# A change to a kernel

A Trainium2 kernel in raw Bass for eight cores. Each change is traced through the code before it is run; then its result is given, and at the end why.

## The inputs

From the reference program:

~~~python
kernel_name = 'mk_conv_seq_d2_conv_nchw512_594d44'
~~~

The reference program's inputs, by name, type and shape, before any split over the cores:

~~~text
x: float32 [8, 512, 32, 32]
L0_conv_w_qkv: float32 [1536, 512]
L0_conv_w_proj: float32 [512, 512]
L0_conv_gamma: float32 [512]
L0_conv_beta: float32 [512]
L1_conv_norm_w: float32 [512]
L1_conv_norm_b: float32 [512]
L1_conv_qkv_w: float32 [1536, 512]
L1_conv_qkv_b: float32 [1536]
L1_conv_proj_w: float32 [512, 512]
L1_conv_proj_b: float32 [512]
~~~

## The kernel

This version passes the check below. Parts that the changes do not touch are left out, as marked.

~~~python
import math
from contextlib import ExitStack
import concourse.bass as bass
import concourse.mybir as mybir
import numpy as np
F32 = mybir.dt.float32
F16 = mybir.dt.float16
ALU = mybir.AluOpType
ACT = mybir.ActivationFunctionType
AX = mybir.AxisListType
CORES = 8
LAYERS = 2
P = 128
HALF = 64
COLS = 512
GROUP = 64
EPS = 1e-5
WEIGHT_SCALE = 16.0
# ... lines 19 to 22 left out
OPEN_MAX_SLOTS = (0, 4)
# ... lines 24 to 27 left out
TURN_SLOTS = (None, (14, 16), (13, 15), (10, 11))
V_SLOTS = ((16, 25), (16, 30), (18, 30))
LAST_V_SLOTS = (0, 5)
HELD = ((0, 1), (1, 1), (2, 0))
HELD_SLOTS = (14, 28)
# ... lines 33 to 42 stand in the diff
X1_BIAS_SLOTS = {11: 0, 13: 1, 15: 2, 17: 3}
SUM_SLOTS = {2: 0, 3: 1, 5: 2, 7: 3}
LAST_SUM_SLOTS = {29: (0,), 30: (1,), 31: (2, 3)}
OPEN_WEIGHT_ACTS = {6: 0, 8: 1, 11: 2, 13: 3}
OPEN_WEIGHT_MAXIMA = {3: 0, 8: 1, 9: 2, 10: 3}
# ... lines 48 to 62 left out
def build_program():
    C, N = 512, 1024
    CT = C // P
    PAIRS = CT
    MT = N // P
    NH = N // COLS
    QT = COLS // P
    PW = 3 * P
    ATT = PAIRS * SLOTS
    UNITS = ATT // MT
    RING = 4
    EXP_SCALE = float(HALF) ** -0.5 / WEIGHT_SCALE ** 2
    UNSCALE = 1.0 / WEIGHT_SCALE ** 2
    SHIFT_BONUS = math.log(HEADROOM) / EXP_SCALE / SHIFT_UNIT
    VW, VL = 136, 72
    assert (MT, NH, 2 * NH * MT) == (8, 2, SLOTS)
# ... lines 79 to 84 left out
    items = []
    for L in range(LAYERS):
        items += [("v", L, 0, 1)]
        for p in range(PAIRS):
            if p < PAIRS - 1:
                items += [("qk", L, p + 1, k) for k in range(4)]
            else:
                items += [("v", L, p, 1)]
            if p:
                items += [("turn", L, p - 1, half) for half in range(NH)]
            if p < PAIRS - 1:
                items += [("v", L, p + 1, half) for half in range(2 if p < PAIRS - 2 else 1)]
        items += [("turn", L, PAIRS - 1, half) for half in range(NH)]
    INDEX = {item: n for n, item in enumerate(items)}
    PROJ_INDEX = {it: n for n, it in enumerate(PROJ_ORDER)}
    ACT_READ = {it: n + 1 for n, it in enumerate(i for i in ACT_READS if i[0] != "turn")}
    DVE_READ = {it: n + 1 for n, it in enumerate(i for i in DVE_READS if i[0] in ("cross", "square"))}
# ... lines 102 to 106 left out
    for L in range(LAYERS):
# ... lines 108 to 169 left out
    SIDE = [side_slots(p) for p in range(PAIRS)]
# ... lines 171 to 181 left out
    OPEN_ACT = [{it: n for n, it in enumerate(acts)} for acts in open_acts]
    open_lows = [(Q0, 0), (K0, 0), (K1, 0)]
    open_rests = [(K0, 1), (Q0, 1), (K1, 1), (Q1, 0), (Q1, 1), "v"]
    OPEN_REST = {it: n for n, it in enumerate(open_rests)}
    ACTS, LOWS, RESTS = len(open_acts[0]), len(open_lows), len(open_rests)
    WEIGHTS = {(*at, t): (name, k) for at, name, slots in WEIGHT_SETS for k, t in enumerate(slots)}
    in_time = [((QKV, 0, p), k) for p in range(2) for k in range(CT)] + [WEIGHTS[at] for at in sorted(WEIGHTS)]
    W_DONE = {it: n + 1 for n, it in enumerate(in_time)}
    LOWS_AT = {(*at, *place): (name, k) for (at, name, _), places in zip(WEIGHT_SETS, LOW_SLOTS)
               for k, place in enumerate(places)}
    assert [LOWS_AT[at] for at in sorted(LOWS_AT)] == in_time[2 * CT:]
    with ExitStack() as ctx:
        def sb(name, shape, dt):
            return ctx.enter_context(nc.sbuf_tensor(name, shape, dt))
        def bank(name):
            return ctx.enter_context(nc.psum_tensor(name, [P, COLS], F32))
        def sem(name):
            return ctx.enter_context(nc.semaphore(name))
        w_hi = sb("w_hi", [P, CT, 4 * C], F16)
        w_lo = sb("w_lo", [P, CT, 4 * C], F16)
# ... lines 202 to 204 left out
        x_hi = sb("x_hi", [P, CT, N], F16)
        x_lo = sb("x_lo", [P, CT, N], F16)
        q_a = sb("q_a", [P, 2, 2, N], F16)
        q_b = sb("q_b", [P, 2, 2, N], F16)
        k_a = sb("k_a", [P, 2, 2, N], F16)
        k_b = sb("k_b", [P, 2, 2, N], F16)
        v = sb("v", [P, 2, MT, 2, VW], F16)
        p_f32 = sb("p_f32", [P, RING, 2 * COLS], F32)
        p_hi = sb("p_hi", [P, 2, MT, COLS], F16)
        p_lo = sb("p_lo", [P, 2, MT, COLS], F16)
# ... lines 215 to 217 left out
        o_hi = sb("o_hi", [P, CT, N], F16)
        o_lo = sb("o_lo", [P, CT, N], F16)
        o_hi_f32, o_lo_f32 = (t[:, :, :].rearrange("p c n -> p (c n)").bitcast(F32) for t in (o_hi, o_lo))
        open_whole = {it: o_hi_f32[:, n * COLS:(n + 1) * COLS] for n, it in enumerate((Q0, Q1, K0, K1))}
# ... lines 222 to 225 left out
        group_mean = sb("group_mean", [P, P], F32)
        params = sb("params", [P, 8 * CT], F32)
        no_bias = sb("no_bias", [P, 1], F32)
        qkv_bias, proj_bias = params[:, 0:3 * CT], params[:, 3 * CT:4 * CT]
        gain = (params[:, 4 * CT:5 * CT], params[:, 6 * CT:7 * CT])
        offset = (params[:, 5 * CT:6 * CT], params[:, 7 * CT:8 * CT])
        maxes = sb("maxes", [P, 2, 2, MT], F32)
        shift_rows = sb("shift_rows", [MT, 3, P], F16)
        recip = sb("recip", [P, 2, QT], F32)
        x_sums = sb("x_sums", [P, 2, CT], F32)
        late = sb("late", [P, NH, 7, CT], F32)
        early = sb("early", [P, 5, CT], F32)
# ... lines 238 to 244 stand in the diff
        norm_b = [sb(f"norm_b{n}", [P, CT], F32) for n in range(2)]
        norm_a_unscaled = sb("norm_a_unscaled", [P, CT], F32)
        res_bias = sb("res_bias", [P, CT], F32)
        minus_half = sb("minus_half", [P, CT], F32)
        s_bank = [bank("s_bank0"), bank("s_bank1")]
        o_bank = [bank("o_bank0"), bank("o_bank1")]
        m_bank = [bank("m_bank0"), bank("m_bank1"), o_bank[1]]
        g_bank = [bank("g_bank0"), bank("g_bank1")]
        open_bank = [{Q0: o_bank[0], Q1: o_bank[1], K0: g_bank[0], K1: g_bank[1], "v": s_bank[1]},
                     {Q0: o_bank[0], Q1: s_bank[1], K0: g_bank[0], K1: g_bank[1], "v": o_bank[1]}]
        x_loaded = [[sem(f"x_loaded{nh}_{k}") for k in range(CT)] for nh in range(NH)]
        w_loaded = [sem(f"w_loaded{k}") for k in range(CT)]
# ... lines 257 to 262 stand in the diff
        open_made, open_act, open_low, open_rest = sem("open_made"), sem("open_act"), sem("open_low"), sem("open_rest")
        g_made, g_high, g_free = sem("g_made"), sem("g_high"), sem("g_free")
        proj_made, act_read, dve_read = sem("proj_made"), sem("act_read"), sem("dve_read")
        q_copied = [sem(f"q_copied{h}") for h in range(2)]
        k_copied = [sem(f"k_copied{h}") for h in range(2)]
        max_made, max_read = sem("max_made"), sem("max_read")
        rows_joined = sem("rows_joined")
        shift_placed = [sem("shift_placed0"), sem("shift_placed1")]
        late_shift_placed = sem("late_shift_placed")
        s_made, p_made, p_rest, p_rest_last = sem("s_made"), sem("p_made"), sem("p_rest"), sem("p_rest_last")
        o_made, o_recip, o_read = sem("o_made"), sem("o_recip"), sem("o_read")
        links = sem("links")
        x1_made, h_made, x1_biased = sem("x1_made"), sem("h_made"), sem("x1_biased")
        h_made_act = sem("h_made_act")
        x_squared, x_summed = sem("x_squared"), sem("x_summed")
        early_ready, early_made, late_ready, late_made = (sem(name) for name in ("early_ready", "early_made", "late_ready",
                                                                                 "late_made"))
        var_ready = [sem(f"var_ready{n}") for n in range(2)]
        rstd_ready = [sem(f"rstd_ready{n}") for n in range(2)]
        norm_ready = sem("norm_ready")
        out_ready, stored = sem("out_ready"), sem("stored")
# ... lines 284 to 288 left out
        def sums_bank(u):
            return o_bank[u == UNITS - 1]
        def half_cols(nh):
            return slice(nh * COLS, (nh + 1) * COLS)
# ... lines 293 to 296 left out
        def proj_bank(L, ot, nh):
            first = INDEX[("turn", L, PAIRS - 1, 1)] % 2
            if nh:
                return (m_bank[0:2] + s_bank)[ot]
# ... lines 301 to 312 left out
        def bias(L, column, rows=slice(0, P)):
            return qkv_bias[rows, column:column + 1] if L else no_bias[rows, :]
# ... lines 315 to 326 left out
        def _(sp):
# ... lines 328 to 331 left out
            def place_shift(L, p, h, part=None):
# ... lines 333 to 335 left out
                if part is not None:
                    t0, t1, slot = part * QT, (part + 1) * QT, 2 * part
                row = q_b[r:r + 1, p % 2, h, t0 * P:t1 * P].rearrange("o (a n) -> o a n", a=t1 - t0)
                done = late_shift_placed if part == 1 else shift_placed[h]
                sp.dma_start(row, shift_rows[0:t1 - t0, slot, :]).then_inc(done, 16)
            def open_layer(L):
                for what, h in ((K1, 0), (K1, 1), (Q1, 0), (Q1, 1)):
                    sp.wait_ge(open_act, L * ACTS + OPEN_ACT[L][("high", what, h)] + 1)
# ... lines 344 to 346 left out
            def load_x(k, nh):
                sp.dma_start(x_f32[:, k, half_cols(nh)], x[k * P:(k + 1) * P, half_cols(nh)]).then_inc(x_loaded[nh][k], 16)
# ... lines 349 to 394 left out
            for n, (ot, nh) in enumerate(PROJ_ORDER):
                sp.wait_ge(out_ready, n + 1)
                sp.dma_start(out[ot * P:(ot + 1) * P, half_cols(nh)], y[:, ot, half_cols(nh)]).then_inc(stored, 16)
            sp.wait_ge(stored, 16 * CT * NH)
        @block.gpsimd
        def _(pool):
            steps = [0]
            def step(ins):
                steps[0] += 1
                ins.then_inc(const_step, 1)
                pool.wait_ge(const_step, steps[0])
            step(pool.memset(no_bias[:, :], 0.0))
            step(pool.memset(ident[:, :], 0.0))
            step(pool.affine_select(out=ident[:, :], in_=ident[:, :], compare_op=ALU.not_equal, fill=1.0, base=0,
                                    pattern=[[-1, P]], channel_multiplier=1))
            step(pool.memset(row_max, 0.0))
            step(pool.memset(group_mean[:, :], 0.0))
# ... lines 412 to 417 stand in the diff
                    r = shift_row(h)
                    step(pool.memset(k_b[own(1 - h), st, h, :], 0.0))
                    step(pool.memset(k_b[r:r + 1, st, h, :], SHIFT_UNIT))
                    step(pool.memset(q_b[own(1 - h), st, h, :], 0.0))
                step(pool.memset(v[:, st, :, :, HALF:HALF + 1], 1.0))
                pool.engine_nop().then_inc(const_ready, 1)
            def low_parts(L):
                for j in range(POOL_RESTS):
                    u, mt = (2 * j) // MT, (2 * j) % MT
                    pool.wait_ge(p_made, L * ATT + 2 * j + 2)
                    pool.tensor_tensor(p_lo[:, u % 2, mt:mt + 2, :],
                                       p_f32[:, j % RING, :].rearrange("p (t n) -> p t n", t=2),
                                       p_hi[:, u % 2, mt:mt + 2, :], ALU.subtract).then_inc(p_rest, 1)
            def open_layer(L):
                for n, it in enumerate(open_rests):
                    what = it if it == "v" else it[0]
                    if n:
                        pool.wait_ge(open_rest, L * RESTS + n)
                    pool.wait_ge(open_act, L * ACTS + max(OPEN_ACT[L][("whole", what)],
                                                          OPEN_ACT[L][("high", "v") if it == "v" else ("high", *it)]) + 1)
                    if it == "v":
                        ins = pool.tensor_tensor(v[:, 0, 0:QT, :, VL:VL + HALF],
                                                 open_whole["v"].rearrange("p (m h d) -> p m h d", m=QT, h=2),
                                                 v[:, 0, 0:QT, :, 0:HALF], ALU.subtract)
                    else:
                        (which, nh), h = open_part(what), it[1]
                        upper, lower, rows = ((q_a, q_b, own(h)), (k_a, k_a, own(1 - h)))[which]
                        ins = pool.tensor_tensor(lower[rows, 0, h, half_cols(nh)], open_whole[what][own(h), :],
                                                 upper[own(h), 0, h, half_cols(nh)], ALU.subtract)
                    ins.then_inc(open_rest, 1)
                pool.wait_ge(open_rest, (L + 1) * RESTS)
            def root(n):
                pool.wait_ge(var_ready[n], 1)
# ... lines 451 to 457 stand in the diff
            open_layer(0)
            low_parts(0)
            for n in range(2):
                root(n)
            for k in range(CT):
                x_rest(k)
# ... lines 464 to 467 left out
        def _(pe):
            def qkv_terms(p, which, k, cols):
                wh, wl = w_hi[:, k, qkv_cols(p, which)], w_lo[:, k, qkv_cols(p, which)]
                return [(wh, x_hi[:, k, cols]), (wh, x_lo[:, k, cols]), (wl, x_hi[:, k, cols])]
# ... lines 472 to 477 left out
            def proj_terms(ot, nh, c0, c1):
                cols, terms = half_cols(nh), []
                for c in range(c0, c1):
                    wh, wl = w_hi[:, c, proj_cols(ot)], w_lo[:, c, proj_cols(ot)]
                    terms += [(wh, o_hi[:, c, cols]), (wh, o_lo[:, c, cols]), (wl, o_hi[:, c, cols])]
                return terms
            def claim(item):
                n = INDEX[item]
                if n >= 2:
                    pe.wait_ge(*free(items[n - 2]))
            def products(item, k0=0, k1=None):
                what, L, a, b = item
                g = bank_of(item)
                areas = [g[:, :]]
                if what == "qk":
                    terms = [t for k in range(CT) for t in qkv_terms(a, b // 2, k, half_cols(b % 2))]
                elif what == "v":
# ... lines 495 to 504 left out
            def maximum(item):
                what, L, p, h, *rest = item
# ... lines 507 to 509 left out
                m = m_bank[MAX_BANK[n]]
                if what == "shift":
# ... lines 512 to 524 left out
            def proj_read(L, ot, nh):
                if L:
                    pe.wait_ge(out_ready, PROJ_INDEX[ot, nh] + 1)
                else:
                    pe.wait_ge(act_read, ACT_READ["y", ot, nh])
            def turn(L, p, half):
# ... lines 531 to 534 left out
                pe.wait_ge(o_read, L * UNITS + 4 * p + 3 + half)
# ... lines 536 to 539 left out
            def scores(L, T):
# ... lines 541 to 561 left out
                pe.matmul(s[:, :], k_b[:, st, h, keys], q_b[:, st, h, half_cols(nh)], start=False, stop=True)\
                    .then_inc(s_made, 1)
            def weighted_sum(L, u, q):
                p, h, buf = u // 4, (u // 2) % 2, u % 2
                st, o, U = p % 2, sums_bank(u), L * UNITS + u
                if q == 0:
                    pe.wait_ge(p_rest, L * POOL_RESTS + (MT // 2) * (u + 1))
                    if u:
                        pe.wait_ge(o_read, U)
# ... lines 571 to 583 left out
            def last_sum(L, mt):
                p, u = PAIRS - 1, UNITS - 1
# ... lines 586 to 592 left out
                for q in range(QT):
# ... lines 594 to 599 left out
                    ins = pe.matmul(o[:, c:c + HALF + 1], lo, v[:, st, mt, h, 0:HALF + 1], start=False, stop=last,
                                    skip_group_check=True)
                if mt == MT - 1:
                    ins.then_inc(o_made, 1)
            def open_products(L, it, k):
                which, nh = open_part(it)
                terms = qkv_terms(0, which, k, half_cols(nh))
                for n, term in enumerate(terms):
# ... lines 608 to 611 left out
            def open_layer(L):
                for k in range(CT):
                    pe.wait_ge(w_low, W_DONE[(QKV, L, 0), k])
                    pe.wait_ge(*x_split(L, k, 0))
                    if k == 0 and L:
                        pe.wait_ge(o_read, L * UNITS)
# ... lines 618 to 623 stand in the diff
                    for k in range(run):
                        last = pe.matmul(open_bank[L]["v"][:, j * P:(j + 1) * P], *terms[j * run + k], start=(k == 0),
                                         stop=(k == run - 1))
                    if j == QT - 1:
                        last.then_inc(open_made, 1)
# ... lines 629 to 642 left out
                else:
                    for j in range(QT):
                        first_values(j)
                    pe.wait_ge(x1_made, len(X1_ORDER))
# ... lines 647 to 663 left out
                rest = range(2 * QT, 2 * MT - OPEN_MAX_SLOTS[1])
                for n in rest:
                    maximum(("max", L, 0, 0, *OPEN_MAXIMA[1][n - 2 * QT]))
                    a = size // 2 + (n - rest.start) * (size // 2) // len(rest)
                    products(("v", L, 0, 1), a, size // 2 + (n + 1 - rest.start) * (size // 2) // len(rest))
            def attend(L):
                for p in range(PAIRS):
                    maxes, side, _ = SIDE[p]
                    for t in range(SLOTS):
# ... lines 673 to 684 left out
                        if p and t in TURN_SLOTS[p]:
                            turn(L, p - 1, TURN_SLOTS[p].index(t))
                        if p == PAIRS - 1 and t == LATE_TURN_SLOT:
                            turn(L, p, 0)
                        for it, k0, k1 in side[t]:
# ... lines 690 to 693 left out
                            if it[0] == "held":
                                if it[1:] == HELD[0] and k0 == 0:
                                    pe.wait_ge(w_low, W_DONE[(PROJ, L), CT - 1])
                                    pe.wait_ge(*free(("turn", L, PAIRS - 2, 1)))
# ... lines 698 to 703 left out
                        if p == PAIRS - 1:
                            for q in LATE_SUM_SLOTS.get(t, ()):
                                weighted_sum(L, UNITS - 2, q)
# ... lines 707 to 709 left out
            def close(L):
# ... lines 711 to 717 left out
                pe.wait_ge(*free(("turn", L, PAIRS - 1, 0)))
                project(L, 2, 0, part, whole)
                project(L, 3, 0, 0, whole)
                turn(L, PAIRS - 1, 1)
# ... lines 722 to 726 left out
                for n, (ot, nh) in enumerate(PROJ_ORDER[2:]):
                    if n == 1:
                        pe.wait_ge(*free(("turn", L, PAIRS - 1, 1)))
                    project(L, ot, nh, part if nh else 0, whole)
            def early_means():
                pe.wait_ge(early_ready, 1)
                pe.wait_ge(o_read, UNITS)
# ... lines 734 to 748 stand in the diff
        @block.scalar
        def _(act):
            def weights_high(name, k):
                target, source = weight_parts(name, k, w_hi)
                act.activation(target, source, ACT.Copy, scale=WEIGHT_SCALE).then_inc(w_high, 1)
# ... lines 754 to 762 left out
            def open_layer(L):
                for n, (what, it, *h) in enumerate(open_acts[L]):
# ... lines 765 to 768 left out
                    if it == "v":
                        target = open_whole["v"] if what == "whole" else v[:, 0, 0:QT, :, 0:HALF]
                        if what == "high":
# ... lines 772 to 774 left out
                        ins = act.activation(target, source, ACT.Copy)
                    else:
                        which, nh = open_part(it)
                        rows = own(h[0]) if h else slice(0, P) if it == Q1 else own(1)
                        target = (q_a, k_a)[which][rows, 0, h[0], half_cols(nh)] if h else open_whole[it][rows, :]
                        ins = act.activation(target, source[rows, :], ACT.Identity, bias=bias(L, which * CT, rows))
                    ins.then_inc(open_act, 1)
                evict(("v", L, 0, 1))
            def evict(item):
                what, L, a, b = item
                act.wait_ge(g_made, INDEX[item] + 1)
                g, cols = bank_of(item), half_cols(b % 2)
                if what == "qk":
                    which, st = b // 2, a % 2
                    for h in range(2):
                        last = act.activation((q_a, k_a)[which][own(h), st, h, cols], g[own(h), :], ACT.Identity,
                                              bias=bias(L, which * CT + a, own(h)))
                    last.then_inc(g_high, 1)
                elif what == "v":
                    act.activation(v[:, a % 2, 4 * b:4 * b + 4, :, 0:HALF],
                                   g[:, :].rearrange("p (m h d) -> p m h d", m=4, h=2), ACT.Copy).then_inc(g_high, 1)
                elif what == "turn":
                    act.activation(o_hi[:, a, cols], g[:, :], ACT.Identity, bias=bias(L, 2 * CT + a)).then_inc(g_high, 1)
            def exps(L, T):
                u, j, G = T // MT, T // 2, L * ATT + T
                U, s = L * UNITS + u, s_bank[T % 2]
# ... lines 801 to 805 left out
                act.activation(p_f32[:, j % RING, half_cols(T % 2)], s[:, :], ACT.Exp, scale=EXP_SCALE)
# ... lines 807 to 823 left out
            def add_bias(k):
                act.activation(x_f32[:, k, :], x_f32[:, k, :], ACT.Identity, bias=res_bias[:, k:k + 1])\
                    .then_inc(x1_biased, 1)
            def copy_y(ot, nh):
                act.wait_ge(proj_made, PROJ_INDEX[ot, nh] + 1)
                act.wait_ge(x_squared, ot + 1)
                if (ot, nh) in CROSS_FIRST:
                    act.wait_ge(dve_read, DVE_READ["cross", ot, nh])
                act.activation(y[:, ot, half_cols(nh)], proj_bank(0, ot, nh)[:, :], ACT.Identity, scale=UNSCALE,
                               bias=no_bias[:, :], accum_out=late[:, nh, 1, ot:ot + 1]).then_inc(act_read, 1)
            def square_y(ot, nh):
                act.wait_ge(act_read, ACT_READ["y", ot, nh])
                act.activation(x_lo[:, ot, half_cols(nh)], y[:, ot, half_cols(nh)], ACT.Square,
                               accum_out=late[:, nh, 2, ot:ot + 1]).then_inc(act_read, 1)
            def close(L):
                evict(("turn", L, PAIRS - 1, 0))
                if L:
                    evict(("turn", L, PAIRS - 1, 1))
                    return
                for what, ot, *nh in ACT_READS:
                    if what == "turn":
                        evict(("turn", L, PAIRS - 1, 1))
                    elif what == "y":
                        copy_y(ot, *nh)
                    else:
                        square_y(ot, *nh)
            def x_round(k, nh):
                act.wait_ge(norm_ready, 1)
# ... lines 852 to 864 stand in the diff
                split_x(k, 0)
            for k in range(CT):
                split_x(k, 1)
            act.wait_ge(const_ready, 1)
            open_layer(0)
            attend(0)
# ... lines 871 to 879 stand in the diff
            close(1)
        @block.vector
        def _(dve):
            def weights_low(name, k):
                high, source = weight_parts(name, k, w_hi)
                target, _ = weight_parts(name, k, w_lo)
                dve.wait_ge(w_high, W_DONE[name, k])
                dve.scalar_tensor_tensor(out=target, in0=source, scalar=WEIGHT_SCALE, in1=high, op0=ALU.mult,
                                         op1=ALU.subtract).then_inc(w_low, 1)
            def qk_low(L, p, which, nh, h, source):
                upper, lower, rows = ((q_a, q_b, own(h)), (k_a, k_a, own(1 - h)))[which]
                c, cols = which * CT + p, half_cols(nh)
                return dve.scalar_tensor_tensor(out=lower[rows, p % 2, h, cols], in0=source[own(h), :],
                                                scalar=bias(L, c, own(h)), in1=upper[own(h), p % 2, h, cols],
                                                op0=ALU.add, op1=ALU.subtract)
            def v_low(p, half, source):
                return dve.tensor_tensor(v[:, p % 2, 4 * half:4 * half + 4, :, VL:VL + HALF],
                                         source[:, :].rearrange("p (m h d) -> p m h d", m=4, h=2),
                                         v[:, p % 2, 4 * half:4 * half + 4, :, 0:HALF], ALU.subtract)
            def evict(item):
                what, L, a, b = item
                g, cols = bank_of(item), half_cols(b % 2)
                dve.wait_ge(g_high, HIGHS[item] + 1)
                if what == "qk":
                    for h in range(2):
                        last = qk_low(L, a, b // 2, b % 2, h, g)
                elif what == "v":
                    last = v_low(a, b, g)
                else:
                    last = dve.scalar_tensor_tensor(out=o_lo[:, a, cols], in0=g[:, :], scalar=bias(L, 2 * CT + a),
                                                    in1=o_hi[:, a, cols], op0=ALU.add, op1=ALU.subtract)
                last.then_inc(g_free, 1)
            def read_maximum(item):
                what, L, p, h, *rest = item
                n = MAX_INDEX[item]
                dve.wait_ge(max_made, n + 1)
                m = m_bank[MAX_BANK[n]]
                if what == "shift":
                    tiles, slot = (MT, h) if p or h else (QT, 2 * rest[0])
                    dve.tensor_scalar(shift_rows[0:tiles, slot, :], m[0:tiles, 0:P], -1.0 / SHIFT_UNIT, SHIFT_BONUS,
                                      ALU.mult, ALU.add).then_inc(max_read, 1)
                else:
                    nt, mh = rest
                    dve.tensor_reduce(maxes[:, h, mh, nt:nt + 1], m[:, :], AX.X, ALU.max).then_inc(max_read, 1)
            def join_rows(item):
                _, L, p, h, part = item
# ... lines 926 to 930 left out
            def divide(L, u):
                h, nh, U, p = (u // 2) % 2, u % 2, L * UNITS + u, u // 4
                dve.wait_ge(o_made, U + 1)
                if u % 4 == 0 and U:
                    dve.wait_ge(g_made, INDEX[("turn", L, p - 1, 1) if p else ("turn", L - 1, PAIRS - 1, 1)] + 1)
                o = sums_bank(u)[:, 0:QT * (HALF + 1)].rearrange("p (q d) -> p q d", d=HALF + 1)
                dve.reciprocal(recip[:, u % 2, :], o[:, :, HALF]).then_inc(o_recip, 1)
                dve.wait_ge(o_recip, U + 1)
                dve.tensor_tensor(o_pair[:, nh * QT:(nh + 1) * QT, own(h)], o[:, :, 0:HALF],
                                  recip[:, u % 2, :].unsqueeze(2).to_broadcast([P, QT, HALF]), ALU.mult)\
                    .then_inc(o_read, 1)
# ... lines 942 to 960 left out
            def attend(L):
                for p in range(PAIRS):
                    maxes_at, _, evictions = SIDE[p]
                    for t in range(SLOTS):
# ... lines 965 to 983 left out
                        if L == 0 and p == X_SUM_PAIR and t in X_SUM_SLOTS:
                            k = X_SUM_SLOTS[t]
                            dve.tensor_reduce(x_sums[:, 0, k:k + 1], x_f32[:, k, :], AX.X, ALU.add).then_inc(x_summed, 1)
# ... lines 987 to 990 left out
            def last_rest(L, T):
                u, j = T // MT, T // 2
                dve.wait_ge(p_made, L * ATT + T + 1)
                dve.tensor_tensor(p_lo[:, u % 2, T % MT, :], p_f32[:, j % RING, half_cols(T % 2)],
                                  p_hi[:, u % 2, T % MT, :], ALU.subtract).then_inc(p_rest_last, 1)
            def square_of_y(ot, nh):
                dve.wait_ge(act_read, ACT_READ["y", ot, nh])
                cols = half_cols(nh)
                dve.scalar_tensor_tensor(out=x_lo[:, ot, cols], in0=y[:, ot, cols], scalar=1.0, in1=y[:, ot, cols], op0=ALU.mult, op1=ALU.mult,
                                         accum_out=late[:, nh, 2, ot:ot + 1])
                dve.engine_nop().then_inc(dve_read, 1)
            def x_times_y(ot, nh):
                cols = half_cols(nh)
# ... lines 1004 to 1006 left out
                else:
                    dve.wait_ge(act_read, ACT_READ["y", ot, nh])
                    source = y[:, ot, cols]
                dve.scalar_tensor_tensor(out=x_hi[:, ot, cols], in0=x_f32[:, ot, cols], scalar=offset[0][:, ot:ot + 1],
                                         in1=source, op0=ALU.add, op1=ALU.mult,
                                         accum_out=late[:, nh, 0, ot:ot + 1])
                dve.engine_nop().then_inc(dve_read, 1)
            def finish(ot, nh):
                dve.wait_ge(proj_made, CT * NH + PROJ_INDEX[ot, nh] + 1)
                dve.wait_ge(x1_biased, ot + 1)
                cols = half_cols(nh)
                dve.scalar_tensor_tensor(out=y[:, ot, cols], in0=proj_bank(1, ot, nh)[:, :], scalar=UNSCALE,
                                         in1=x_f32[:, ot, cols], op0=ALU.mult, op1=ALU.add).then_inc(out_ready, 1)
            def close(L):
                last_rest(L, ATT - 2)
                last_rest(L, ATT - 1)
                evict(("turn", L, PAIRS - 1, 0))
                divide(L, UNITS - 1)
                if L:
                    for n, (ot, nh) in enumerate(PROJ_ORDER):
                        if n == 2:
                            evict(("turn", L, PAIRS - 1, 1))
                        finish(ot, nh)
                    return
                for what, *at in DVE_READS:
                    ot, nh = at[0] if at else 0, at[1:]
                    if what == "turn":
                        evict(("turn", L, PAIRS - 1, 1))
                    elif what == "cross":
                        x_times_y(ot, *nh)
                    elif what == "early":
                        early_variance()
                    elif what == "columns":
                        late_columns(ot)
                    else:
                        square_of_y(ot, *nh)
            chain = [0]
            def link(*steps):
                for ins in steps:
                    ins.then_inc(links, 1)
                chain[0] += len(steps)
                return chain[0]
# ... lines 1049 to 1055 stand in the diff
                both, scaled = small_one(0), small_one(1)
                dve.wait_ge(x_squared, CT)
                dve.wait_ge(x_summed, CT)
                link(dve.tensor_copy(gamma, gain[0][:, :]), dve.tensor_copy(by_gain[:, 2, :], gain[0][:, :]))
                link(dve.scalar_tensor_tensor(out=plain, in0=beta, scalar=float(N), in1=one_x, op0=ALU.mult, op1=ALU.add))
                need(link(dve.tensor_scalar(counts, gain[0][:, :], float(N), None, ALU.mult)))
                for ot in range(CT):
                    factor = UNSCALE if (ot, 1) in CROSS_FIRST else 1.0
                    link(dve.tensor_scalar(by_gain[:, 0, ot:ot + 1], gain[0][:, ot:ot + 1], factor, None, ALU.mult))
                link(dve.tensor_tensor(by_gain[:, 3, :], gamma, gamma, ALU.mult),
                     dve.tensor_tensor(by_gain[:, 4, :], gamma, gamma, ALU.mult),
                     dve.tensor_tensor(early[:, 3, :], gamma, plain, ALU.mult),
                     dve.tensor_tensor(early[:, 4, :], gamma, counts, ALU.mult))
                need(link(dve.tensor_tensor(both, one_x, plain, ALU.add)))
                need(link(dve.tensor_tensor(scaled, both, beta, ALU.mult)))
# ... lines 1071 to 1095 stand in the diff
                if (ot, nh) in FROM_PSUM:
                    source, a = proj_bank(0, ot, nh)[:, :], norm_a_unscaled
                dve.scalar_tensor_tensor(out=x_f32[:, ot, cols], in0=source, scalar=a[:, ot:ot + 1],
                                         in1=x_f32[:, ot, cols], op0=ALU.mult, op1=ALU.add).then_inc(x1_made, 1)
# ... lines 1100 to 1156 stand in the diff
                dve.tensor_scalar(h_f32[:, ot, cols], x_f32[:, ot, cols], norm_a[1][:, ot:ot + 1], norm_b[1][:, ot:ot + 1],
# ... lines 1158 to 1164 stand in the diff
                cols = half_cols(nh)
                dve.wait_ge(x_high, nh * CT + k + 1)
                dve.tensor_tensor(x_lo[:, k, cols], x_f32[:, k, cols], x_hi[:, k, cols], ALU.subtract).then_inc(x_low, 1)
            for k in range(CT):
                weights_low((QKV, 0, 0), k)
                x_rest_half(k, 0)
            for k in range(CT):
                x_rest_half(k, 1)
            dve.wait_ge(const_ready, 1)
            dve.wait_ge(params_loaded, 16)
            dve.tensor_scalar(qkv_bias, qkv_bias, WEIGHT_SCALE, None, ALU.mult).then_inc(params_ready, 1)
# ... lines 1176 to 1197 stand in the diff
    return nc
def kernel(x, L0_conv_w_qkv, L0_conv_w_proj, L0_conv_gamma, L0_conv_beta, L1_conv_norm_w, L1_conv_norm_b,
           L1_conv_qkv_w, L1_conv_qkv_b, L1_conv_proj_w, L1_conv_proj_b):
    from concourse.bass_utils import run_bass_kernel_spmd
# ... lines 1202 to 1220 left out
~~~

## The check

Each version is built for the chip and then run in the instruction-level simulator with its race detector on. The run must end, and the outputs must be finite and agree with the reference within bounds. A version can fail by a data race, a semaphore race, a deadlock, NaN or inf, wrong values, a read of memory that it has not written, or a refusal by the build. The simulator fills memory that was never written with NaN and refuses most reads of bytes that still belong to an earlier tile.

## Change 1, to the kernel above

~~~diff
--- before.py
+++ after.py
@@ -33,10 +33,16 @@
 LATE_SUM_SLOTS = {26: (0,), 27: (1,), 28: (2, 3)}
 LATE_DIVIDE_SLOT, LATE_TURN_SLOT = 29, 30
 PROJ_ORDER = ((2, 0), (3, 0), (1, 0), (0, 1), (1, 1), (2, 1), (3, 1), (0, 0))
-ACT_READS = (('y', 2, 0), ('square', 2, 0), ('y', 3, 0), ('square', 3, 0), ('turn', 1), ('y', 1, 0), ('square', 1, 0), ('y', 0, 1), ('square', 0, 1), ('y', 1, 1), ('square', 1, 1), ('y', 2, 1), ('square', 2, 1), ('y', 3, 1), ('y', 0, 0), ('square', 0, 0))
-DVE_READS = (('cross', 2, 0), ('cross', 3, 0), ('turn', 1), ('early',), ('cross', 1, 0), ('cross', 1, 1), ('cross', 0, 1), ('cross', 2, 1), ('cross', 3, 1), ('square', 3, 1), ('cross', 0, 0), ('columns', 0))
+ACT_READS = (("y", 2, 0), ("square", 2, 0), ("y", 3, 0), ("square", 3, 0), ("turn", 1), ("y", 1, 0), ("y", 0, 1),
+             ("y", 1, 1), ("y", 2, 1), ("square", 0, 1), ("y", 3, 1), ("square", 2, 1), ("square", 3, 1), ("y", 0, 0), ("square", 0, 0))
+DVE_READS = (("cross", 2, 0), ("cross", 3, 0), ("turn", 1), ("early",), ("cross", 1, 0), ("cross", 1, 1), ("cross", 0, 1),
+             ("square", 1, 0), ("cross", 3, 1), ("cross", 2, 1), ("square", 1, 1), ("columns", 1), ("cross", 0, 0),
+             ("columns", 0))
 CROSS_FIRST = ((1, 1), (3, 1))
 EARLY_SLOT = 28
+H_BY_ACT = (1, 3)
+WARM_OPEN = (18, 14)
+WARM_NEXT = (11, 22)
 X1_ORDER = ((0, 0), (1, 0), (2, 0), (3, 0), (0, 1), (1, 1), (2, 1), (3, 1))
 FROM_PSUM = ((0, 0), (1, 0), (0, 1), (1, 1), (2, 1), (3, 1))
 X1_BIAS_PAIR = 1
@@ -238,7 +244,7 @@
         early_mean = sb("early_mean", [P, 5, CT], F32)
         late_mean = sb("late_mean", [P, 6, CT], F32)
         by_gain = sb("by_gain", [P, 5, CT], F32)
-        small = [sb(f"small{n}", [P, CT], F32) for n in range(9)]
+        small = [sb(f"small{n}", [P, CT], F32) for n in range(7)]
         var = [sb(f"var{n}", [P, CT], F32) for n in range(2)]
         rstd = [sb(f"rstd{n}", [P, CT], F32) for n in range(2)]
         norm_a = [sb(f"norm_a{n}", [P, CT], F32) for n in range(2)]
@@ -257,6 +263,7 @@
         pair_loaded = [sem(f"pair_loaded{p}") for p in range(1, PAIRS)]
         next_loaded = [sem(f"next_loaded{n}") for n in range(2)]
         proj_loaded, params_loaded = sem("proj_loaded"), sem("params_loaded")
+        means_filled, table_loaded = sem("means_filled"), sem("table_loaded")
         const_step, const_ready, params_ready = sem("const_step"), sem("const_ready"), sem("params_ready")
         w_high, w_low, x_high, x_low = sem("w_high"), sem("w_low"), sem("x_high"), sem("x_low")
         x_low_pool = sem("x_low_pool")
@@ -412,6 +419,7 @@
             for g in range(P // GROUP):
                 area = slice(g * GROUP, (g + 1) * GROUP)
                 step(pool.memset(group_mean[area, area], 1.0 / (GROUP * N)))
+            pool.engine_nop().then_inc(means_filled, 1)
             step(pool.memset(minus_half[:, :], -0.5))
             for st in range(2):
                 for h in range(2):
@@ -451,7 +459,7 @@
                 pool.tensor_tensor(rstd[n][:, :], var[n][:, :], minus_half[:, :], ALU.pow).then_inc(rstd_ready[n], 1)
             def x_rest(k):
                 cols = half_cols(1)
-                pool.wait_ge(h_made_act, k + 1)
+                pool.wait_ge(h_made_act, len(H_BY_ACT) + k + 1)
                 pool.wait_ge(x_high, (NH + 1) * CT + k + 1)
                 pool.tensor_tensor(x_lo[:, k, cols], h_f32[:, k, cols], x_hi[:, k, cols], ALU.subtract)\
                     .then_inc(x_low_pool, 1)
@@ -618,6 +626,8 @@
                         pe.wait_ge(*free(("turn", L - 1, PAIRS - 1, 1)))
                     for it in (Q0, K0):
                         open_products(L, it, k)
+                    if L == 0 and k == 0:
+                        keep_busy(m_bank[0], WARM_OPEN[1])
                 terms = [t for j in range(QT) for t in v_terms(0, j)]
                 run = len(terms) // QT
                 def first_values(j):
@@ -734,15 +744,24 @@
                 pe.matmul(o_bank[1][:, 0:5 * CT].rearrange("p (s c) -> p s c", c=CT), group_mean[:, :], early[:, :, :],
                           start=True, stop=True).then_inc(early_made, 1)
             def late_means():
-                pe.wait_ge(late_ready, 1)
                 means = o_bank[1][:, 5 * CT:11 * CT].rearrange("p (s c) -> p s c", c=CT)
-                for nh in range(NH):
-                    ins = pe.matmul(means, group_mean[:, :], late[:, nh, 1:7, :], start=(nh == 0), stop=(nh == NH - 1))
+                for n, nh in enumerate((1, 0)):
+                    pe.wait_ge(late_ready, n + 1)
+                    ins = pe.matmul(means, group_mean[:, :], late[:, nh, 1:7, :], start=(n == 0), stop=(n == 1))
                 ins.then_inc(late_made, 1)
+            def keep_busy(bank, count):
+                halves = group_mean[:, :].bitcast(F16)
+                for _ in range(count):
+                    pe.matmul(bank[:, 0:2 * P], halves[:, 0:P], halves[:, :], start=True, stop=True)
+            pe.wait_ge(means_filled, 1)
+            keep_busy(m_bank[0], WARM_OPEN[0])
             open_layer(0)
             attend(0)
             close(0)
+            pe.wait_ge(o_read, UNITS)
+            keep_busy(o_bank[0], WARM_NEXT[0])
             late_means()
+            keep_busy(o_bank[0], WARM_NEXT[1])
             open_layer(1)
             attend(1)
             close(1)
@@ -852,13 +871,15 @@
                 act.wait_ge(x1_made, X1[k, nh])
                 act.activation(x_hi[:, k, half_cols(nh)], x_f32[:, k, half_cols(nh)], ACT.Identity,
                                scale=norm_a[1][:, k:k + 1], bias=norm_b[1][:, k:k + 1]).then_inc(x_high, 1)
-            def normalise(k):
-                cols = half_cols(1)
+            def normalise(k, nh):
+                cols = half_cols(nh)
                 act.activation(h_f32[:, k, cols], x_f32[:, k, cols], ACT.Identity, scale=norm_a[1][:, k:k + 1],
                                bias=norm_b[1][:, k:k + 1]).then_inc(h_made_act, 1)
             def split_x(k, nh):
                 act.wait_ge(x_loaded[nh][k], 16)
                 act.activation(x_hi[:, k, half_cols(nh)], x_f32[:, k, half_cols(nh)], ACT.Copy).then_inc(x_high, 1)
+            act.wait_ge(const_step, 1)
+            act.activation(norm_a[0][:, 0:1], no_bias[:, :], ACT.Copy).then_inc(table_loaded, 1)
             for k in range(CT):
                 act.wait_ge(w_loaded[k], 16)
                 weights_high((QKV, 0, 0), k)
@@ -871,9 +892,11 @@
             close(0)
             for k in range(CT):
                 x_round(k, 0)
+                if k in H_BY_ACT:
+                    normalise(k, 0)
             for k in range(CT):
                 x_round(k, 1)
-                normalise(k)
+                normalise(k, 1)
             act.wait_ge(params_ready, 1)
             open_layer(1)
             attend(1)
@@ -1049,7 +1072,7 @@
             def need(n):
                 dve.wait_ge(links, n)
             def small_one(n):
-                return small[n][:, :]
+                return small[n][:, :] if n < 7 else early[:, n - 7, :]
             def early_terms():
                 gamma, beta, one_x = by_gain[:, 1, :], offset[0][:, :], x_sums[:, 0, :]
                 plain, counts = early[:, 0, :], early[:, 1, :]
@@ -1071,25 +1094,23 @@
                 dve.tensor_tensor(early[:, 2, :], x_sums[:, 1, :], scaled, ALU.add).then_inc(early_ready, 1)
             def early_variance():
                 em = early_mean
+                sq, product, c0, rest, counts2, x_gain = (small_one(n) for n in (0, 1, 8, 9, 10, 11))
                 dve.wait_ge(early_made, 1)
                 need(link(dve.tensor_copy(em[:, :, :], o_bank[1][:, 0:5 * CT].rearrange("p (s c) -> p s c", c=CT))))
-                need(link(dve.tensor_tensor(small_one(0), em[:, 0, :], em[:, 0, :], ALU.mult)))
-                link(dve.scalar_tensor_tensor(out=small_one(8), in0=em[:, 2, :], scalar=EPS, in1=small_one(0),
-                                              op0=ALU.add, op1=ALU.subtract))
+                need(link(dve.tensor_tensor(sq, em[:, 0, :], em[:, 0, :], ALU.mult),
+                          dve.tensor_tensor(counts2, em[:, 1, :], em[:, 1, :], ALU.mult),
+                          dve.tensor_tensor(product, em[:, 0, :], em[:, 1, :], ALU.mult),
+                          dve.tensor_tensor(rest, offset[0][:, :], em[:, 0, :], ALU.subtract)))
+                link(dve.scalar_tensor_tensor(out=c0, in0=em[:, 2, :], scalar=EPS, in1=sq, op0=ALU.add, op1=ALU.subtract),
+                     dve.tensor_tensor(counts2, em[:, 4, :], counts2, ALU.subtract),
+                     dve.tensor_tensor(x_gain, em[:, 3, :], product, ALU.subtract))
             def late_columns(nh):
                 first = 0 if nh else 1
-                if nh == 0:
-                    dve.wait_ge(act_read, max(ACT_READ[what, ot, 0] for what in ("y", "square") for ot in range(CT)))
-                    dve.wait_ge(dve_read, max(DVE_READ["cross", ot, 0] for ot in range(CT)))
-                else:
-                    dve.wait_ge(act_read, len(ACT_READ))
-                    dve.wait_ge(dve_read, len(DVE_READ))
+                dve.wait_ge(act_read, max(n for it, n in ACT_READ.items() if it[2] == nh))
+                dve.wait_ge(dve_read, max(n for it, n in DVE_READ.items() if it[2] == nh))
                 link(dve.tensor_tensor(late[:, nh, 3:5, :], late[:, nh, 0:2, :], by_gain[:, first:first + 2, :], ALU.mult))
-                ins = dve.tensor_tensor(late[:, nh, 5:7, :], late[:, nh, 1:3, :], by_gain[:, 3:5, :], ALU.mult)
-                if nh:
-                    ins.then_inc(late_ready, 1)
-                else:
-                    link(ins)
+                dve.tensor_tensor(late[:, nh, 5:7, :], late[:, nh, 1:3, :], by_gain[:, 3:5, :], ALU.mult)\
+                    .then_inc(late_ready, 1)
             def residual(ot, nh):
                 cols, a = half_cols(nh), norm_a[0]
                 source = y[:, ot, cols]
@@ -1100,57 +1121,65 @@
             def factors():
                 means = o_bank[1][:, 5 * CT:11 * CT].rearrange("p (s c) -> p s c", c=CT)
                 m1, s1, m_cross, m_gain, m_gain2, m_square = (late_mean[:, n, :] for n in range(6))
-                x_mean, counts, _, x_gain, counts2 = (early_mean[:, n, :] for n in range(5))
-                sq, t1, t3, t4, u, w1, z, inverse, c0 = (small_one(n) for n in range(9))
+                x_mean, counts = early_mean[:, 0, :], early_mean[:, 1, :]
+                sq, p1p1, p1n, p1x, m1x, m1n, m1g, inverse, c0, rest, counts2, x_gain = (small_one(n) for n in range(12))
                 a, b = norm_a[0][:, :], norm_b[0][:, :]
                 dve.wait_ge(late_made, 1)
                 need(link(dve.tensor_copy(late_mean[:, :, :], means)))
                 first = link(dve.tensor_tensor(sq, m1, m1, ALU.mult))
-                second = link(dve.tensor_tensor(t1, m1, counts, ALU.mult), dve.tensor_tensor(t3, m1, x_gain, ALU.mult),
-                              dve.tensor_tensor(t4, m1, counts2, ALU.mult))
+                second = link(dve.tensor_tensor(p1p1, m_gain, m_gain, ALU.mult),
+                              dve.tensor_tensor(p1n, m_gain, counts, ALU.mult),
+                              dve.tensor_tensor(p1x, m_gain, x_mean, ALU.mult))
                 need(first)
                 dve.scalar_tensor_tensor(out=var[0][:, :], in0=s1, scalar=EPS, in1=sq, op0=ALU.add, op1=ALU.subtract)\
                     .then_inc(var_ready[0], 1)
+                third = link(dve.tensor_tensor(m1x, m1, x_gain, ALU.mult), dve.tensor_tensor(m1n, m1, counts, ALU.mult),
+                             dve.tensor_tensor(m1g, m1, gain[0][:, :], ALU.mult))
                 need(second)
-                third = link(dve.tensor_tensor(u, m_gain, t1, ALU.subtract), dve.tensor_tensor(w1, m_cross, t3, ALU.subtract),
-                             dve.scalar_tensor_tensor(out=z, in0=m_gain2, scalar=-2.0, in1=t4, op0=ALU.mult, op1=ALU.add))
+                fourth = link(dve.tensor_tensor(p1p1, m_square, p1p1, ALU.subtract),
+                              dve.tensor_tensor(p1n, p1n, m_gain2, ALU.subtract),
+                              dve.tensor_tensor(sq, sq, counts2, ALU.mult),
+                              dve.tensor_tensor(p1x, m_cross, p1x, ALU.subtract))
+                need(third)
                 dve.wait_ge(var_ready[0], 1)
-                link(dve.reciprocal(inverse, var[0][:, :]))
-                need(third)
-                fourth = link(dve.tensor_tensor(t4, z, m1, ALU.mult), dve.tensor_tensor(t1, u, u, ALU.mult),
-                              dve.tensor_tensor(t3, x_mean, u, ALU.mult))
+                link(dve.tensor_tensor(m1n, m_gain, m1n, ALU.subtract), dve.reciprocal(inverse, var[0][:, :]))
                 need(fourth)
-                fifth = link(dve.tensor_tensor(t4, m_square, t4, ALU.add), dve.tensor_tensor(w1, w1, t3, ALU.subtract))
+                fifth = link(dve.tensor_tensor(p1n, p1n, m1, ALU.mult), dve.tensor_tensor(p1p1, p1p1, sq, ALU.add),
+                             dve.tensor_tensor(p1x, p1x, m1x, ALU.subtract))
                 need(fifth)
-                need(link(dve.tensor_tensor(t4, t4, t1, ALU.subtract)))
-                need(link(dve.tensor_tensor(t4, inverse, t4, ALU.mult)))
-                sixth = link(dve.tensor_tensor(t4, t4, c0, ALU.add))
+                sixth = link(dve.scalar_tensor_tensor(out=p1p1, in0=p1n, scalar=2.0, in1=p1p1, op0=ALU.mult, op1=ALU.add))
+                seventh = link(dve.tensor_tensor(m1g, m1g, m1n, ALU.add))
+                need(sixth)
+                need(link(dve.tensor_tensor(p1p1, inverse, p1p1, ALU.mult)))
+                eighth = link(dve.tensor_tensor(c0, p1p1, c0, ALU.add))
+                need(seventh)
                 dve.wait_ge(rstd_ready[0], 1)
-                need(sixth)
-                seventh = link(dve.tensor_tensor(t1, rstd[0][:, :], w1, ALU.mult))
-                eighth = link(dve.tensor_tensor(a, rstd[0][:, :], gain[0][:, :], ALU.mult),
-                              dve.tensor_tensor(u, rstd[0][:, :], u, ALU.mult),
-                              dve.scalar_tensor_tensor(out=norm_a_unscaled[:, :], in0=rstd[0][:, :], scalar=UNSCALE,
-                                                       in1=gain[0][:, :], op0=ALU.mult, op1=ALU.mult))
-                need(seventh)
-                dve.scalar_tensor_tensor(out=var[1][:, :], in0=t1, scalar=2.0, in1=t4, op0=ALU.mult, op1=ALU.add)\
+                ninth = link(dve.tensor_tensor(p1x, rstd[0][:, :], p1x, ALU.mult))
+                tenth = link(dve.tensor_tensor(m1g, rstd[0][:, :], m1g, ALU.mult))
+                scales = link(dve.scalar_tensor_tensor(out=norm_a_unscaled[:, :], in0=rstd[0][:, :], scalar=UNSCALE,
+                                                       in1=gain[0][:, :], op0=ALU.mult, op1=ALU.mult),
+                              dve.tensor_tensor(a, rstd[0][:, :], gain[0][:, :], ALU.mult))
+                need(max(eighth, ninth))
+                dve.scalar_tensor_tensor(out=var[1][:, :], in0=p1x, scalar=2.0, in1=c0, op0=ALU.mult, op1=ALU.add)\
                     .then_inc(var_ready[1], 1)
-                need(eighth)
-                ninth = link(dve.tensor_tensor(sq, m1, a, ALU.mult), dve.tensor_tensor(u, u, x_mean, ALU.add))
+                need(tenth)
+                need(link(dve.tensor_tensor(rest, rest, m1g, ALU.subtract)))
+                eleventh = link(dve.tensor_tensor(rest, rest, gain[1][:, :], ALU.mult))
+                need(scales)
                 residual(*X1_ORDER[0])
-                need(ninth)
-                tenth = link(dve.tensor_tensor(b, offset[0][:, :], sq, ALU.subtract))
-                need(tenth)
-                eleventh = link(dve.tensor_tensor(u, b, u, ALU.subtract))
-                link(dve.tensor_tensor(res_bias[:, :], b, proj_bias[:, :], ALU.add))
                 need(eleventh)
-                need(link(dve.tensor_tensor(u, u, gain[1][:, :], ALU.mult)))
                 dve.wait_ge(rstd_ready[1], 1)
-                twelfth = link(dve.tensor_tensor(z, rstd[1][:, :], u, ALU.mult))
+                twelfth = link(dve.tensor_tensor(m1n, rstd[1][:, :], rest, ALU.mult))
                 link(dve.tensor_tensor(norm_a[1][:, :], rstd[1][:, :], gain[1][:, :], ALU.mult))
                 need(twelfth)
-                dve.tensor_tensor(norm_b[1][:, :], z, offset[1][:, :], ALU.add).then_inc(norm_ready, 1)
+                dve.tensor_tensor(norm_b[1][:, :], m1n, offset[1][:, :], ALU.add).then_inc(norm_ready, 1)
+                link(dve.tensor_tensor(sq, m1, a, ALU.mult))
                 dve.wait_ge(norm_ready, 1)
+            def bias_of_x1():
+                b, m1_scaled = norm_b[0][:, :], small_one(0)
+                need(chain[0])
+                need(link(dve.tensor_tensor(b, offset[0][:, :], m1_scaled, ALU.subtract)))
+                link(dve.tensor_tensor(res_bias[:, :], b, proj_bias[:, :], ALU.add))
             def normalise(ot):
                 cols = half_cols(0)
                 dve.wait_ge(x1_made, X1[ot, 0])
@@ -1158,7 +1187,10 @@
                                   ALU.mult, ALU.add).then_inc(h_made, 1)
             def x_rest(k):
                 cols = half_cols(0)
-                dve.wait_ge(h_made, k + 1)
+                if k in H_BY_ACT:
+                    dve.wait_ge(h_made_act, H_BY_ACT.index(k) + 1)
+                else:
+                    dve.wait_ge(h_made, k - sum(n < k for n in H_BY_ACT) + 1)
                 dve.wait_ge(x_high, NH * CT + k + 1)
                 dve.tensor_tensor(x_lo[:, k, cols], h_f32[:, k, cols], x_hi[:, k, cols], ALU.subtract).then_inc(x_low, 1)
             def x_rest_half(k, nh):
@@ -1176,22 +1208,15 @@
             open_layer(0)
             attend(0)
             close(0)
-            late_columns(1)
             factors()
-            normalise(0)
-            residual(*X1_ORDER[1])
-            x_rest(0)
-            normalise(1)
-            residual(*X1_ORDER[2])
-            x_rest(1)
-            normalise(2)
-            residual(*X1_ORDER[3])
-            x_rest(2)
-            normalise(3)
-            residual(*X1_ORDER[4])
-            x_rest(3)
-            for at in X1_ORDER[5:]:
+            for k in range(CT):
+                if k not in H_BY_ACT:
+                    normalise(k)
+                residual(*X1_ORDER[k + 1])
+                x_rest(k)
+            for at in X1_ORDER[CT + 1:]:
                 residual(*at)
+            bias_of_x1()
             open_layer(1)
             attend(1)
             close(1)
~~~

### Trace

1. The hunks, in order.
- Constants: `ACT_READS` and `DVE_READS` are reordered. Squares (1,0) and (1,1) move to DVE and square (3,1) moves to ACT. `("columns", 1)` is new, as are `H_BY_ACT`, `WARM_OPEN` and `WARM_NEXT`.
- `small` shrinks from 9 tiles to 7.
- Semaphores `means_filled` and `table_loaded` are added.
- Pool: a nop increments `means_filled`, and `x_rest` waits 2 higher on `h_made_act`.
- PE: `keep_busy` writes `m_bank[0]` and `o_bank[0]`; `late_means` takes half 1 first.
- ACT: a warming Copy into `norm_a[0]`, and `normalise(k, nh)`.
- DVE: `small_one` from 7 upward lies in `early`; `early_variance`, `late_columns`, `factors`, `bias_of_x1`, `x_rest` and the final loop change.

2. Read counts. ACT without its turn: y20=1, sq20=2, y30=3, sq30=4, y10=5, y01=6, y11=7, y21=8, sq01=9, y31=10, sq21=11, sq31=12, y00=13, sq00=14. DVE: c20=1, c30=2, c10=3, c11=4, c01=5, sq10=6, c31=7, c21=8, sq11=9, c00=10. There are eight y, eight crosses, and 6+2 squares with no pair repeated, so every `late` column has one writer.

3. Can the two orders block each other? ACT y11 waits `dve_read` 4; before it DVE needs only act 5 (c10) and the projection of (1,1). ACT y31 waits 7; DVE needs act 6 for c01 and 5 for sq10 first, both earlier on ACT. DVE c21 needs act 8 and sq11 needs 7. Columns 1 waits act 12 and dve 9; ACT reaches 12 once c31 is done. c00 needs 13; columns 0 needs 14 and 10. No cycle appears. The lines of `project` are left out, but `proj_read` takes its number from `ACT_READ`, which is rebuilt.

4. Do the filters in `late_columns` work? Turns are excluded from both dictionaries, so `it[2]` exists. The DVE square's accumulator is followed by the nop that increments `dve_read`, and that count is awaited. `by_gain` is finished before, since the `need` calls in `early_variance` cover earlier links. The first product carries only a link, while the second increments `late_ready`. Vector instructions are a strict FIFO, and the Trainium skill gives a pipeline flush before the next op starts, so the second completing covers the first.

5. `late_means` waits 1 for nh=1 and 2 for nh=0. Columns 1 precedes columns 0 in `DVE_READS`, so each wait meets the right half. The first matmul has start, the second stop, with nothing between. They write `o_bank[1]` columns 20..43. The start clears bits over the bank but leaves data, and the early columns were copied out before any `late_ready`.

6. `keep_busy` operands: `group_mean` is [128,128] F32, viewed as [128,256] F16. Stationary is 128 wide and the output is 256 columns, within a bank. All bytes are set by memsets awaited through `const_step` before the nop on `means_filled`. 1/65536 is 0x37800000; its halves are 0 and 0x3780, finite as fp16. The function is defined after `open_layer` in the same body but before its first call.

7. Does `m_bank[0]` collide at the opening? `open_bank[0]` uses o0, o1, g0, g1 and s1. The 14 matmuls after k=0 sit between partial groups in o0 and g0, which are different banks. The first maxima follow on PE itself, and DVE reads only after `max_made`.

8. Does `o_bank[0]` still hold data after `close(0)`? Sums of every unit but the last use it, and their DVE reads end before `o_read` = UNITS, awaited directly before. The half-0 return of `proj_bank` is left out. Half 1 takes m0, m1, s0 and s1. Printed clues place half 0 in the g banks: `first` is a turn parity; held (2,0) waits for a turn's release; and only (0,0) and (1,0) of half 0 are in `FROM_PSUM`, which suits (2,0) and (3,0) being overwritten. This would break if (0,0) or (1,0) sat in `o_bank[0]`. That is not fully shown, but the evidence points away from it. The second burst of 22 uses o0 while DVE reads o1, another bank; layer 1's Q0 overwrites o0 in PE order.

9. ACT warming: `const_step` ≥ 1 is the memset of `no_bias`, the first step, so the read is written. The write to `norm_a[0][:, 0:1]` precedes DVE's write through many awaited ACT increments. Nobody waits on `table_loaded`; that blocks nothing.

10. `early` as scratch: indices 7..11 become `early` 0..4. PE's matmul read them; `early_variance` waits `early_made` first. `early_terms` uses only small 0 and 1. `c0`, `rest`, `counts2` and `x_gain` occupy rows 1..4 and `inverse` row 0, with no overlap.

11. `factors`, dependences: `need(link(copy))` covers all of `early_variance`. `m1n` and `inverse` are linked after `fourth`, so `need(fourth)` misses them; their first readers follow `need(fifth)`, whose count is higher. `seventh` is covered before `m1g` is scaled. `need(max(eighth, ninth))` covers `p1x` and `c0`. `sq = sq * counts2` overwrites what var[0] reads with no wait, but that is a read before a write on one engine, and the flush closes it. `need(scales)` precedes the first residual.

12. `factors`, values. Variance of g(y−m1): (m_square−m_gain²) + 2·m1·(m_gain·counts−m_gain2) + m1²·(E[g²]−counts²); this is what `p1p1` holds after `sixth`. Covariance: m_cross−m_gain·x_mean − m1·(E[xg]−x_mean·counts); this is `p1x`. Shift: offset−x_mean−rstd·(m1·gain+m_gain−m1·counts); this is `rest`. All agree with the old expansion.

13. `res_bias` now comes after `norm_ready`. Does `add_bias` read it early? It runs in pair 1 of `attend(1)`. ACT has by then awaited scores that depend on DVE maxima and shift rows, which DVE issues after `bias_of_x1`. `sq = m1*a` is covered by `need(chain[0])`.

14. `h_made_act`: k=1 gives 1, k=3 gives 2, half 1 gives 3..6. Pool waits 2+k+1 = 3..6. DVE waits 1 for k=1 and 2 for k=3; `h_made` is 1 for k=0 and 2−1+1=2 for k=2. ACT's `x_round(1,0)` needs residual (1,0), issued in trip 0, and `x_round(3,0)` needs residual (3,0), issued in trip 2, so no wait cycle. The storage of `h_f32` is left out; the ACT writes follow `norm_ready` and their own `x1_made`.

15. Scratch in `x_lo`: the DVE squares are awaited through `dve_read` before `norm_ready`, which orders the ACT and Pool writes that follow.

16. Weighing: no fault is established. The riskiest new access is the `keep_busy` write to `o_bank[0]`, closed for the sums by `pe.wait_ge(o_read, UNITS)` and for projections only by inference. Next is the late `res_bias`, closed by the score dependences. The forecast is that the version passes.

Verdict before the run: it passes the check (chance of passing: 83 in 100).

### Result

The version passed the check.

## Why change 1 passed

A near version failed with a data race:

~~~text
RaceCondition: Single-core race (core 0)
WRITE(late) without proper synchronization with prior op READ(late) which is PE instruction #2678, but this WRITE is only synchronized with PE instructions through #2666.
Prior Instruction I-3635 :  PE Matmult out=[dt.float32@o_bank1_set+20:[[512, 128], [1, 24]]] in=[dt.float32@late_set+32:[[56, 128], [1, 24]], dt.float32@group_mean_set:[[128, 128], [1, 128]]] start_tensor_calc=True stop_tensor_calc=False tile_size=(128, 128) tile_position=(0, 0) 
[cut]
~~~

From that version to this one:

~~~diff
--- before.py
+++ after.py
@@ -1209,5 +1209,4 @@
             attend(0)
             close(0)
-            late_columns(1)
             factors()
             for k in range(CT):
~~~

In this change `late_means` reads half 1 first: it waits for `late_ready` 1 and then runs `late[:, nh, 1:7, :]` for nh=1. The two columns calls now come from `DVE_READS`, `("columns", 1)` before `("columns", 0)`, so rows 3 to 6 of each half are written once, before that half's increment. `factors` writes nothing in `late`, and its first wait is `late_made`.

The near version kept the old `late_columns(1)` before `factors()`. That third call writes `late[:, 1, 3:5, :]` and `late[:, 1, 5:7, :]` again. Its waits, on `act_read` and `dve_read`, are already met by the first call, and nothing waits for PE's read.

The message fits. Half 1 starts at 7·4 = 28 floats, and row 1 adds 4, which gives `late_set+32`. The output offset 20 is 5·CT. Start True and stop False mark the first matmul, the one for nh=1. The writing instruction is not printed, but the deleted line is the only difference and adds the only further writes of `late`, so the write belongs to this third call. The rule that a rewrite must be ordered after PE's read comes from the message.

Deleting the call leaves one `late_columns` call per half. In the kernel before the change the same call was half 1's only one, and it raised the only `late_ready`, so PE read after it.

The trace in hindsight. The forecast was right. Steps 4 and 5 decided this point, through one columns call per half in order, but no step named the deleted `late_columns(1)` or asked what a repeated call would do.

Step 3 is false in "DVE needs only act 5 (c10) and the projection": DVE also passes the turn's `g_high` and `early_made` first.

Step 4 is false in resting on "a pipeline flush": the Trainium skill's VectorE page says that drain is not a data-visibility fence. The checker accepted the single increment; the chip is not run. Step 11's "the flush closes it" leans on the same drain, and that page adds that an instruction that is not held starts earlier.

Step 15 names the wrong later writers: in the printed lines DVE and Pool write `x_lo` after `norm_ready`, while ACT writes `x_hi` and `h_f32`.

Step 8 guessed the half-0 banks, whose lines are left out; the pass settles that doubt for the simulator. Step 13's score dependences and step 14's `h_f32` storage also rest partly on left-out lines.

To carry over. When a consumer is split to start on one half earlier, check that the old producer call for that half is gone, or that it waits for the consumer's read, before trusting the new waits.
